# A change to a kernel

A Trainium2 kernel in Tile. Each change is traced through the code before it is run; then its result is given, and at the end why.

## The inputs

From the reference program:

~~~python
kernel_name = 'mk_gps_d1_gnn_r8_efc6e2'
~~~

The reference program's inputs, by name, type and shape:

~~~text
x: float32 [12500, 256]
src: int32 [200000]
dst: int32 [200000]
L0_gnn_Wl0: float32 [256, 256]
L0_gnn_bl0: float32 [256]
L0_gnn_Wr0: float32 [256, 256]
L0_gnn_Wl1: float32 [256, 256]
L0_gnn_bl1: float32 [256]
L0_gnn_Wr1: float32 [256, 256]
L0_gnn_Wl2: float32 [256, 256]
L0_gnn_bl2: float32 [256]
L0_gnn_Wr2: float32 [256, 256]
L0_mix_W_qkv: float32 [256, 384]
L0_mix_W_out: float32 [128, 256]
L0_mix_b_out: float32 [256]
L0_ffn_router_w: float32 [8, 256]
L0_ffn_w1: float32 [8, 256, 256]
L0_ffn_b1: float32 [8, 256]
L0_ffn_w2: float32 [8, 256, 256]
L0_ffn_b2: float32 [8, 256]
~~~

## The kernel

This version passes the check below. Parts that the changes do not touch are left out, as marked.

~~~python
import math
from collections import deque
from contextlib import ExitStack
import concourse.bass as bass
import concourse.tile as tile
from concourse import mybir
from concourse._compat import with_exitstack
F32 = mybir.dt.float32
BF = mybir.dt.bfloat16
I32 = mybir.dt.int32
U16 = mybir.dt.uint16
U32 = mybir.dt.uint32
AF = mybir.ActivationFunctionType
OP = mybir.AluOpType
AX = mybir.AxisListType
DVE = mybir.EngineType.DVE
PSUM = bass.MemoryType.PSUM
DRAM = bass.MemoryType.DRAM
P = 128
D = 256
HEADS = 4
HD = 32
NE = 8
EPS = 1e-5
SLOPE = 0.01
G = 4
RING = 16
W = D + 1
AHEAD = 8
MSGS = 32
STOP = object()
@with_exitstack
def gps_kernel(ctx: ExitStack, tc: tile.TileContext, x, src, dst, wlr, bl, wq, wk, wv,
               w_out, b_out, rw, w1, b1, w2, b2, out):
    nc = tc.nc
    N = x.shape[0]
    E = src.shape[0]
    NB = (N + P - 1) // P
    tail = N - (NB - 1) * P
    EP = max(p for p in range(1, P + 1) if E % p == 0)
    EC = E // EP
    NCH = max(c for c in range(1, 6) if EC % c == 0)
    CW = EC // NCH
    NS = (E + NB * (P - 1)) // P
    groups = [(b, min(G, NB - b)) for b in range(0, NB, G)]
    falling = [(max(NB - r - G, 0), min(G, NB - r)) for r in range(0, NB, G)]
    NG = len(groups)
    NC = (NS + P - 1) // P
    FAR = 1 << 21
    def ends_by(r):
        p = 1 - math.sqrt((NB - r) * P / (NB * P)) if r < NB else 1.0
        spread = math.sqrt(E * p * (1 - p)) / P
        return int(E * p / P + r / 2 + 4.5 * math.hypot(spread, math.sqrt(r / 12)) + 2)
    due = [min(ends_by(min(r + G, NB)), NS) for r in range(0, NB, G)]
    consts = ctx.enter_context(tc.tile_pool(name="consts", bufs=1))
    dram = ctx.enter_context(tc.tile_pool(name="dram", bufs=1, space=DRAM))
    edges = dram.tile([E + P, 2], I32, name="edges")
    y_tab = [dram.tile([NB * P, D], F32, name=f"y{i}") for i in range(3)]
    z_tab = [dram.tile([NB * P, D], F32, name=f"z{i}") for i in range(3)]
    q_tab = dram.tile([P, NB * P], F32, name="q_tab")
    def rows(t, b, n):
        return t[b * P:(b + n) * P, :].rearrange("(j p) d -> p j d", p=P)
    def load_x(t, b, n):
        if b + n < NB or tail == P:
            nc.sync.dma_start(t[:, :n, :], rows(x, b, n))
            return
        nc.vector.memset(t, 0.0)
        if n > 1:
            nc.sync.dma_start(t[:, :n - 1, :], rows(x, b, n - 1))
        nc.sync.dma_start(t[:tail, n - 1, :], x[N - tail:N, :])
    def spread(t):
        return bass.AP(tensor=t.tensor, offset=t.offset,
                       ap=[[0, P], [D, t.shape[0]], [1, D]])
    diff = consts.tile([P, P], I32, name="diff")
    nc.gpsimd.iota(diff, pattern=[[1, P]], base=0, channel_multiplier=-1)
    ident = consts.tile([P, P], F32, name="ident")
    nc.vector.tensor_scalar(ident, diff, 0.0, None, op0=OP.is_equal)
    cols = consts.tile([P, P], F32, name="cols")
    nc.gpsimd.iota(cols, pattern=[[1, P]], base=0, channel_multiplier=0,
                   allow_small_or_imprecise_dtypes=True)
    ones = consts.tile([P, P], F32, name="ones")
    nc.vector.memset(ones, 1.0)
    due_sb = consts.tile([1, NG], F32, name="due_sb")
    for g in range(NG):
        nc.gpsimd.memset(due_sb[:, g:g + 1], float(due[g]))
    eps = consts.tile([P, 1], F32, name="eps")
    nc.vector.memset(eps, EPS)
    bl_sb = consts.tile([P, 3, D], F32, name="bl_sb")
    bo_sb = consts.tile([P, 1, D], F32, name="bo_sb")
    cw_sb = consts.tile([P, D], F32, name="cw_sb")
    slot_stack = ctx.enter_context(ExitStack())
    slotp = slot_stack.enter_context(tc.tile_pool(name="slotp", bufs=1, side="right"))
    where = slotp.tile([1, NS], I32, name="where")
    other = slotp.tile([1, 1], I32, name="other")
    src_of = slotp.tile([P, NC * P], I32, name="src_of")
    dst_of = slotp.tile([P, NC * P], F32, name="dst_of")
    def layer_norm(pool, o, t, n):
        st = pool.tile([P, G, nc.vector.BN_STATS_DIM], F32, name="st")
        mv = pool.tile([P, G, nc.vector.BN_AGGR_DIM], F32, name="mv")
        for j in range(n):
            nc.vector.bn_stats(st[:, j, :], t[:, j, :])
            nc.vector.bn_aggr(mv[:, j, :], st[:, j, :])
        rs = pool.tile([P, G], F32, name="rs")
        nc.scalar.activation(rs[:, :n], mv[:, :n, 1], AF.Sqrt, bias=eps)
        nc.vector.reciprocal(rs[:, :n], rs[:, :n])
        for j in range(n):
            nc.vector.tensor_scalar(o[:, j, :], t[:, j, :], mv[:, j, 0:1], rs[:, j:j + 1],
                                    op0=OP.subtract, op1=OP.mult)
    def linear(psum, bufs, pool, layer, w, hT, b, n):
        for j in range(n):
            if j % 2 == 0:
                yz = pool.tile([P, 2, 2 * D], F32, name="yz")
            p = psum.tile([P, 2 * D], F32, name="p_mm", tag="p_mm", bufs=bufs)
            for k in range(2):
                nc.tensor.matmul(p, hT[:, k, j * P:(j + 1) * P], w[:, k, :],
                                 start=(k == 0), stop=(k == 1))
            nc.scalar.copy(yz[:, j % 2, :D], p[:, :D])
            nc.vector.tensor_add(yz[:, j % 2, D:], p[:, D:], bl_sb[:, layer, :])
            if j % 2 == 1 or j == n - 1:
                m = j % 2 + 1
                nc.sync.dma_start(rows(y_tab[layer], b + j + 1 - m, m), yz[:, :m, :D])
                nc.sync.dma_start(rows(z_tab[layer], b + j + 1 - m, m), yz[:, :m, D:])
            yield
    with ExitStack() as first:
        keep = first.enter_context(tc.tile_pool(name="keep", bufs=1))
        sort = first.enter_context(tc.tile_pool(name="sort", bufs=1))
        work = first.enter_context(tc.tile_pool(name="work", bufs=2))
        psum = first.enter_context(tc.tile_pool(name="psum1", bufs=1, space=PSUM))
        blk = sort.tile([EP, EC], BF, name="blk")
        val = sort.tile([EP, EC, 2], I32, name="val")
        def blocks_of(o, t, lo):
            nc.vector.tensor_scalar(lo, t, P - 1, None, op0=OP.bitwise_and)
            nc.vector.tensor_scalar(t, t, 7, None, op0=OP.logical_shift_right)
            nc.vector.tensor_scalar(o, t, float(NB), None, op0=OP.min)
            nc.vector.scalar_tensor_tensor(t, o, float(P), lo, op0=OP.mult, op1=OP.add)
        for c in range(NCH):
            s = slice(c * CW, (c + 1) * CW)
            dst_i = work.tile([EP, CW], I32, name="dst_i", tag="t0")
            nc.sync.dma_start(dst_i, dst.rearrange("(p c) -> p c", p=EP)[:, s])
            src_i = work.tile([EP, CW], I32, name="src_i", tag="t1")
            nc.scalar.dma_start(src_i, src.rearrange("(p c) -> p c", p=EP)[:, s])
            lo = work.tile([EP, CW], I32, name="lo", tag="t2", bufs=1)
# ... lines 143 to 145 left out
        fill = sort.tile([P, 2], I32, name="fill")
# ... lines 147 to 151 left out
        nxt_i = sort.tile([EP, 1], I32, name="nxt_i")
        nc.vector.memset(nxt_i, FAR)
        nc.sync.dma_start(nxt_i[:EP - 1], dst.rearrange("(p c) -> p c", p=EP)[1:, 0:1])
        nxt = sort.tile([EP, 1], BF, name="nxt")
        nxt_lo = sort.tile([EP, 1], I32, name="nxt_lo")
        blocks_of(nxt, nxt_i, nxt_lo)
        falls = sort.tile([EP, NCH + 1], F32, name="falls")
        for c in range(NCH):
            s = slice(c * CW, min((c + 1) * CW, EC - 1))
            less = work.tile([EP, CW], BF, name="less", tag="eq")
# ... lines 162 to 165 left out
        fall = sort.tile([EP, 1], F32, name="fall")
        nc.vector.tensor_reduce(fall, falls, AX.X, OP.max)
        p_fall = psum.tile([1, 1], F32, name="p_fall", tag="p_sm")
        nc.tensor.matmul(p_fall, fall, ones[:EP, 0:1], start=True, stop=True)
        fall_i = sort.tile([1, 1], I32, name="fall_i")
# ... lines 171 to 173 left out
        def place_all():
            n_of = sort.tile([EP, NCH, NB + 1], F32, name="n_of")
            for c in range(NCH):
                for b in range(NB + 1):
                    eq = work.tile([EP, CW], BF, name="eq0", tag="eq")
# ... lines 179 to 181 left out
            n_all = sort.tile([EP, NB + 1], F32, name="n_all")
# ... lines 183 to 186 left out
            upper = sort.tile([P, P], F32, name="upper")
            nc.vector.tensor_scalar(upper, diff, 0.0, None, op0=OP.is_gt)
            p_tot = psum.tile([P, NB + 1], F32, name="p_tot", tag="p_sm")
            nc.tensor.matmul(p_tot, ones[:EP, :], n_all, start=True, stop=True)
            ends = sort.tile([EP, NB + 1], F32, name="ends_e")
            nc.vector.tensor_tensor_scan(ends, ones[:EP, :NB + 1], p_tot[:EP], 0.0,
                                         op0=OP.mult, op1=OP.add)
            base = [sort.tile([EP, NB + 1], F32, name=f"base{c}") for c in range(NCH)]
            nc.vector.tensor_sub(base[0], ends, p_tot[:EP])
            nc.vector.tensor_scalar(base[0], base[0], -1.0, None, op0=OP.add)
            p_ear = psum.tile([P, NB + 1], F32, name="p_ear", tag="p_sm")
# ... lines 198 to 201 left out
            ones_w = sort.tile([EP, CW], U16, name="ones_w")
            nc.vector.memset(ones_w, 1)
            for c in range(NCH):
                s = slice(c * CW, (c + 1) * CW)
                pos = work.tile([EP, CW], F32, name="pos", tag="t0")
                nc.vector.memset(pos, 0.0)
                for b in range(NB + 1):
                    eq = work.tile([EP, CW], U16, name="eq", tag="eq")
                    nc.vector.tensor_scalar(eq, blk[:, s], float(b), None, op0=OP.is_equal)
                    run = work.tile([EP, CW], F32, name="run", tag="t1")
# ... lines 212 to 214 left out
                at = work.tile([EP, CW], I32, name="at", tag="t2", bufs=1)
# ... lines 216 to 228 left out
        NK = (E + P - 1) // P
        first_of = sort.tile([P, 1], F32, name="first_of")
        nc.gpsimd.iota(first_of, pattern=[[0, 1]], base=0, channel_multiplier=P,
                       allow_small_or_imprecise_dtypes=True)
        first_r = sort.tile([P, NB + 1], F32, name="first_r")
        nc.gpsimd.iota(first_r, pattern=[[P, NB + 1]], base=0, channel_multiplier=0,
                       allow_small_or_imprecise_dtypes=True)
        KC = (NK + P - 1) // P
        samp_i = sort.tile([P, KC], I32, name="samp_i")
# ... lines 238 to 243 left out
        samp = sort.tile([P, KC], F32, name="samp")
        nc.vector.tensor_copy(samp, samp_i)
        p_lt = psum.tile([P, 1], F32, name="p_lt", tag="p_sm")
        for c in range(KC):
            past = work.tile([P, NB + 1], F32, name="past_s", tag="past_c")
# ... lines 249 to 251 left out
        row0 = sort.tile([NB + 1, 1], F32, name="row0")
        nc.vector.tensor_scalar(row0, p_lt[:NB + 1], -1.0, 0.0, op0=OP.add, op1=OP.max)
        nc.vector.tensor_scalar(row0, row0, float(P), None, op0=OP.mult)
        row_i = sort.tile([NB + 1, 1], I32, name="row_i")
        nc.vector.tensor_copy(row_i, row0)
        near = sort.tile([NB + 1, P, 2], I32, name="near")
# ... lines 258 to 260 left out
        start_c = sort.tile([P, 1], F32, name="start_c")
        nc.vector.memset(start_c, 0.0)
        near_lt = sort.tile([NB + 1, P], F32, name="near_lt")
# ... lines 264 to 266 left out
        turn_i = sort.tile([P, NB + 1], I32, name="turn_i")
        nc.gpsimd.iota(turn_i, pattern=[[1, NB + 1]], base=-NB, channel_multiplier=1)
        turn = sort.tile([P, NB + 1], F32, name="turn")
        nc.vector.tensor_scalar(turn, turn_i, 0.0, None, op0=OP.is_equal)
        p_st = psum.tile([P, NB + 1], F32, name="p_st", tag="p_sm")
        nc.tensor.matmul(p_st, start_c.to_broadcast([P, P]), turn, start=True, stop=True)
        starts = sort.tile([P, NB + 1], F32, name="starts")
        nc.vector.tensor_copy(starts, p_st)
        n_i = sort.tile([P, NB], I32, name="n_i")
# ... lines 276 to 278 left out
        slots = sort.tile([P, NB], F32, name="slots")
        nc.vector.tensor_copy(slots, n_i)
        ends = sort.tile([P, NB], F32, name="ends")
        nc.vector.tensor_tensor_scan(ends, ones[:, :NB], slots, 0.0, op0=OP.mult, op1=OP.add)
        shift = sort.tile([P, NB], F32, name="shift")
# ... lines 284 to 286 left out
        step = sort.tile([P, NB], F32, name="step")
        nc.vector.memset(step[:, NB - 1:], float(FAR))
        nc.vector.tensor_sub(step[:, :NB - 1], shift[:, 1:], shift[:, :NB - 1])
        p_en = psum.tile([P, P], F32, name="p_en", tag="p_sm")
        nc.tensor.transpose(p_en[:NB, :], ends, ident)
        end_c = sort.tile([NB, 1], F32, name="end_c")
        nc.vector.tensor_copy(end_c, p_en[:NB, 0:1])
        for s0 in range(0, NS, 512):
            n = min(512, NS - s0)
            nums = work.tile([NB, 512], F32, name="nums", bufs=1)
            nc.gpsimd.iota(nums, pattern=[[1, 512]], base=s0, channel_multiplier=0,
                           allow_small_or_imprecise_dtypes=True)
            past = work.tile([NB, 512], F32, name="past", bufs=1)
            nc.vector.tensor_scalar(past, nums, end_c, None, op0=OP.is_ge)
            p_blk = psum.tile([1, 512], F32, name="p_blk", tag="p_sm")
# ... lines 302 to 304 left out
        late = sort.tile([1, 2 * NG], F32, name="late")
# ... lines 306 to 314 left out
        any_late = sort.tile([1, 1], F32, name="any_late")
        nc.vector.tensor_reduce(any_late, late, AX.X, OP.max)
        nc.vector.tensor_copy(other, any_late)
        slot_no = sort.tile([P, NC], F32, name="slot_no")
        nc.gpsimd.iota(slot_no, pattern=[[P, NC]], base=0, channel_multiplier=1,
                       allow_small_or_imprecise_dtypes=True)
        for c in range(NC):
            past = work.tile([P, NB], F32, name="past_c")
            nc.vector.tensor_scalar(past, ends, slot_no[:, c:c + 1], None, op0=OP.is_le)
            of = work.tile([P, 2], F32, name="of")
# ... lines 325 to 331 left out
            of_i = work.tile([P, 1], I32, name="of_i")
# ... lines 333 to 335 left out
            got = work.tile([P, P, 2], I32, name="got")
# ... lines 337 to 339 left out
            got_f = work.tile([P, 2, P], F32, name="got_f")
# ... lines 341 to 343 left out
            for t, to in ((0, src_of), (1, dst_of)):
                p_t = psum.tile([P, P], F32, name="p_t", tag="p_mm", bufs=5)
                nc.tensor.transpose(p_t, got_f[:, t, :], ident)
                nc.vector.tensor_copy(to[:, c * P:(c + 1) * P], p_t)
        wlr0 = keep.tile([P, 2, 2 * D], F32, name="wlr0")
        nc.scalar.dma_start(wlr0, wlr[:, 0])
        wq_sb = keep.tile([P, 2, HEADS * HD], F32, name="wq_sb")
        nc.scalar.dma_start(wq_sb, wq)
        wkv_sb = keep.tile([P, 2, 2, HEADS * HD], F32, name="wkv_sb")
        nc.scalar.dma_start(wkv_sb[:, :, 0, :], wk)
        nc.scalar.dma_start(wkv_sb[:, :, 1, :], wv)
        wo_sb = keep.tile([P, D], F32, name="wo_sb")
        nc.scalar.dma_start(wo_sb, w_out)
        key = keep.tile([P, NB, P], F32, name="key")
        value = keep.tile([P, NB, P + 1], F32, name="value")
        nc.vector.memset(value[:, :, P:], 1.0)
        tops = keep.tile([P, NG], F32, name="tops")
        for g, (b, n) in enumerate(groups):
            valid = min(N - b * P, n * P)
            xt = work.tile([P, G, D], F32, name="xt")
            load_x(xt, b, n)
            layer_norm(work, xt, xt, n)
            p_tr = psum.tile([P, 2, G * P], F32, name="p_tr", tag="p_tr")
# ... lines 367 to 370 left out
            xT = work.tile([P, 2, G * P], F32, name="xT")
            nc.scalar.copy(xT[:, :, :n * P], p_tr[:, :, :n * P])
            p_k = psum.tile([P, 2 * D], F32, name="p_k", tag="p_mm", bufs=5)
# ... lines 374 to 377 left out
            p_q = psum.tile([P, 2 * D], F32, name="p_q", tag="p_mm", bufs=5)
# ... lines 379 to 381 left out
            qT = work.tile([P, G * P], F32, name="qT")
            nc.scalar.activation(qT[:, :n * P], p_q[:, :n * P], AF.Copy, scale=HD ** -0.5)
            nc.scalar.dma_start(q_tab[:, b * P:(b + n) * P], qT[:, :n * P])
            for j in range(n):
                p_kv = psum.tile([P, 2, P], F32, name="p_kv", tag="p_mm", bufs=5)
# ... lines 387 to 393 left out
        top = keep.tile([P, 1], F32, name="top")
        nc.vector.reduce_max(top, tops, axis=AX.X)
        p_top = psum.tile([P, P], F32, name="p_top", tag="p_sm")
        nc.tensor.transpose(p_top, top.to_broadcast([P, P]), ident)
        top_r = keep.tile([P, 1, P], F32, name="top_r")
        nc.vector.tensor_copy(top_r[:, 0, :], p_top)
        p_ctx = psum.tile([P, P + 1], F32, name="p_ctx", tag="p_sm")
# ... lines 401 to 410 left out
        rsum = keep.tile([P, 1], F32, name="rsum")
        nc.vector.reciprocal(rsum, p_ctx[:, P:])
        ctx_bd = keep.tile([P, P], F32, name="ctx_bd")
# ... lines 414 to 417 left out
        p_ct = psum.tile([P, P], F32, name="p_ct", tag="p_sm")
        nc.tensor.transpose(p_ct, ctx_bd, ident)
        ctx_t = keep.tile([P, P], F32, name="ctx_t")
        nc.vector.tensor_copy(ctx_t, p_ct)
        p_cw = psum.tile([P, D], F32, name="p_cw", tag="p_sm")
        nc.tensor.matmul(p_cw, ctx_t, wo_sb, start=True, stop=True)
        nc.vector.tensor_copy(cw_sb, p_cw)
    def slot(layer, s, at, to_of, msgs, work, psum):
        w = W if layer == 0 else D
        msg = msgs[s % len(msgs)]
        nc.gpsimd.indirect_dma_start(
            out=msg[:, :D], out_offset=None, in_=y_tab[layer],
            in_offset=bass.IndirectOffsetOnAxis(ap=src_of[:, s:s + 1], axis=0))
        hot = work.tile([P, P], F32, name="hot", bufs=4)
        nc.vector.tensor_scalar(hot, cols, dst_of[:, s:s + 1], None, op0=OP.is_equal)
        p = psum.tile([P, W], F32, name="p_agg", bufs=2)
        nc.tensor.matmul(p[:, :w], hot, msg[:, :w], start=True, stop=True)
        to = to_of[:, bass.ds(at, w)]
        nc.vector.tensor_add(to, to, p[:, :w])
    def addresses(s, n, held):
        _, at = nc.values_load_multi_w_load_instructions(
            where[0:1, s:min(s + AHEAD, n)], engines=[DVE], min_val=0,
            max_val=(held - 1) * W, skip_runtime_bounds_check_because="clamped above")
        return at
    def finish(layer, b, n, sums, inv, work):
        r0 = NB - b - n
        if layer == 0:
            nc.vector.tensor_scalar(inv[:, r0:r0 + n], sums[:, :n, D], 1.0, None, op0=OP.max)
            nc.vector.reciprocal(inv[:, r0:r0 + n], inv[:, r0:r0 + n])
        h = work.tile([P, G, D], F32, name="h")
        nc.sync.dma_start(h[:, :n, :], rows(z_tab[layer], b, n))
        for j in range(n):
            i = n - 1 - j
            nc.vector.scalar_tensor_tensor(h[:, j, :], sums[:, i, :D],
                                           inv[:, r0 + i:r0 + i + 1], h[:, j, :],
                                           op0=OP.mult, op1=OP.add)
        nc.vector.memset(sums if layer == 0 else sums[:, :n, :D], 0.0)
        if layer == 2:
            nc.sync.dma_start(rows(z_tab[2], b, n), h[:, :n, :])
            return None
        nc.vector.scalar_tensor_tensor(h[:, :n, :], h[:, :n, :], SLOPE, h[:, :n, :],
                                       op0=OP.mult, op1=OP.max)
        return h
    def products(layer, b, n, h, wlr12, work, psum):
        hT = work.tile([P, 2, G * P], F32, name="hT")
        for k in range(2):
            p_tr = psum.tile([P, G * P], F32, name="p_tr2", tag="p_tr", bufs=1)
            for j in range(n):
                nc.tensor.transpose(p_tr[:, j * P:(j + 1) * P], h[:, j, k * P:(k + 1) * P], ident)
            nc.scalar.copy(hT[:, k, :n * P], p_tr[:, :n * P])
            yield
        yield from linear(psum, 2, work, layer + 1, wlr12[:, layer], hT, b, n)
    def softmaxed(b, n, e):
        work, psum = e.work, e.psum
        xt = work.tile([P, G, D], F32, name="x3")
        load_x(xt, b, n)
        o = work.tile([P, G, D], F32, name="o3")
        nc.sync.dma_start(o[:, :n, :], rows(z_tab[2], b, n))
        qT = work.tile([P, G * P], F32, name="q3")
        nc.sync.dma_start(qT[:, :n * P], q_tab[:, b * P:(b + n) * P])
        yield
        nc.vector.tensor_add(xt[:, :n, :], xt[:, :n, :], bo_sb.to_broadcast([P, n, D]))
        low = work.tile([P, G], F32, name="low")
        nc.vector.tensor_reduce(low[:, :n], o[:, :n, :], AX.X, OP.max, negate=True)
        tot = work.tile([P, G], F32, name="tot")
        for j in range(n):
            ex = work.tile([P, D], F32, name="ex", bufs=1)
# ... lines 485 to 487 left out
        yield
        nc.vector.tensor_sub(low[:, :n], low[:, :n], tot[:, :n])
        for j in range(n):
            p_mix = psum.tile([P, D], F32, name="p_mix", tag="p_sm")
            nc.tensor.matmul(p_mix, qT[:, j * P:(j + 1) * P], cw_sb, start=True, stop=True)
            nc.vector.scalar_tensor_tensor(o[:, j, :], o[:, j, :], low[:, j:j + 1], p_mix,
                                           op0=OP.add, op1=OP.add)
        nc.vector.tensor_add(xt[:, :n, :], xt[:, :n, :], o[:, :n, :])
        yield
        layer_norm(work, o, xt, n)
        yield
        tT = work.tile([P, 2, G * P], F32, name="tT")
        for k in range(2):
            p_tr = psum.tile([P, G * P], F32, name="p_tr3", tag="p_tr", bufs=1)
# ... lines 502 to 504 left out
        nc.vector.tensor_add(xt[:, :n, :], xt[:, :n, :], o[:, :n, :])
        yield
        p_r = psum.tile([P, G, NE], F32, name="p_r", tag="p_sm")
# ... lines 508 to 511 left out
        lg = work.tile([P, G, NE], F32, name="lg")
        nc.vector.tensor_copy(lg[:, :n], p_r[:, :n])
        mx = work.tile([P, G, 1], F32, name="mx")
# ... lines 515 to 517 left out
        yield
        v8 = work.tile([P, G, NE], F32, name="v8")
        i8 = work.tile([P, G, NE], U32, name="i8")
# ... lines 521 to 523 left out
        i8f = work.tile([P, G, NE], F32, name="i8f")
        nc.vector.tensor_copy(i8f[:, :n], i8[:, :n])
        den = work.tile([P, G, 1], F32, name="den")
# ... lines 527 to 529 left out
        comb = work.tile([P, G, NE], F32, name="comb")
        pick = work.tile([P, G, NE], F32, name="pick")
# ... lines 532 to 538 left out
        yield
        p_c = psum.tile([G * NE, P], F32, name="p_c", tag="p_sm")
        nc.tensor.transpose(p_c[:n * NE], comb[:, :n].rearrange("p j e -> p (j e)"), ident)
        combT = work.tile([G * NE, P], F32, name="combT")
        nc.vector.tensor_copy(combT[:n * NE], p_c[:n * NE])
        for j in range(n):
            p_b = psum.tile([P, D], F32, name="p_b", tag="p_sm")
            nc.tensor.matmul(p_b, combT[:n * NE], e.b2[:n * NE, j, :], start=True, stop=True)
            nc.vector.tensor_add(xt[:, j, :], xt[:, j, :], p_b)
        e.made[b] = xt, tT, comb
    def experts(b, n, e):
        work, psum = e.work, e.psum
        xt, tT, comb = e.made.pop(b)
        for i in range(NE):
            hT = work.tile([P, 2, G * P], F32, name="hT3")
            for m in range(2):
                p_h = psum.tile([P, G * P], F32, name="p_h", tag="p_mm", bufs=2)
                for k in range(2):
                    nc.tensor.matmul(p_h[:, :n * P], e.w1[:, i, k, m * P:(m + 1) * P],
                                     tT[:, k, :n * P], start=(k == 0), stop=(k == 1))
                nc.scalar.activation(hT[:, m, :n * P], p_h[:, :n * P], AF.Gelu,
                                     bias=e.b1[:, i, m:m + 1])
                yield
            for j in range(n):
                p_y = psum.tile([P, D], F32, name="p_y", bufs=2)
                for m in range(2):
                    nc.tensor.matmul(p_y, hT[:, m, j * P:(j + 1) * P], e.w2[:, i, m, :],
                                     start=(m == 0), stop=(m == 1))
                nc.vector.scalar_tensor_tensor(xt[:, j, :], p_y, comb[:, j, i:i + 1], xt[:, j, :],
                                               op0=OP.mult, op1=OP.add)
                if j % 2 == 1 or j == n - 1:
                    yield
        if b + n < NB or tail == P:
            nc.sync.dma_start(rows(out, b, n), xt[:, :n, :])
        else:
            if n > 1:
                nc.sync.dma_start(rows(out, b, n - 1), xt[:, :n - 1, :])
            nc.sync.dma_start(out[N - tail:N, :], xt[:tail, n - 1, :])
    class Experts:
        def __init__(self, big, work, psum):
            self.work, self.psum, self.made = work, psum, {}
            self.w1 = big.tile([P, NE, 2, D], F32, name="w1_sb")
            self.w2 = big.tile([P, NE, 2, D], F32, name="w2_sb")
            self.rw = big.tile([P, 2, NE], F32, name="rw_sb")
            nc.scalar.dma_start(self.rw, rw)
            self.b1 = big.tile([P, NE, 2], F32, name="b1_sb")
            nc.scalar.dma_start(self.b1, b1)
            self.b2 = big.tile([G * NE, G, D], F32, name="b2_sb")
            nc.vector.memset(self.b2, 0.0)
            for j in range(G):
                nc.scalar.dma_start(self.b2[j * NE:(j + 1) * NE, j, :], b2)
            for e in range(NE):
                nc.scalar.dma_start(self.w1[:, e], w1[:, e])
                nc.scalar.dma_start(self.w2[:, e], w2[:, e])
    def open_pool(stack, name, **kw):
        return stack.enter_context(tc.tile_pool(name=name, **{"bufs": 1, **kw}))
    def take_messages(lists, n):
        msgs = [lists.tile([P, W], F32, name=f"msg{i}") for i in range(n)]
        for msg in msgs:
            nc.vector.memset(msg[:, D:], 1.0)
        return msgs
    def one_by_one():
        with ExitStack() as stack:
            aggp = open_pool(stack, "agg")
            agg = aggp.tile([P, NB * W], F32, name="agg")
            aggv = agg.rearrange("p (b w) -> p b w", w=W)
            inv = aggp.tile([P, NB], F32, name="inv")
            nc.vector.memset(agg, 0.0)
            nc.vector.tensor_scalar(where, where, float(W), None, op0=OP.mult)
            with ExitStack() as inner:
                lists = open_pool(inner, "lists")
                work = open_pool(inner, "work2", bufs=2)
                psum = open_pool(inner, "psum2", space=PSUM)
                wlr12 = lists.tile([P, 2, 2, 2 * D], F32, name="wlr12")
                nc.sync.dma_start(wlr12, wlr[:, 1:])
                msgs = take_messages(lists, 8)
                for layer in range(3):
                    for s in range(NS):
                        if s % AHEAD == 0:
                            at = addresses(s, NS, NB)
                        slot(layer, s, at[s % AHEAD], agg, msgs, work, psum)
                    for b, n in falling:
                        r0 = NB - b - n
                        h = finish(layer, b, n, aggv[:, r0:r0 + n], inv, work)
                        if layer < 2:
                            for _ in products(layer, b, n, h, wlr12, work, psum):
                                pass
            with ExitStack() as inner:
                e = Experts(open_pool(inner, "big"), open_pool(inner, "work3", bufs=2),
                            open_pool(inner, "psum3", space=PSUM))
                for b, n in falling:
                    for _ in softmaxed(b, n, e):
                        pass
                    for _ in experts(b, n, e):
                        pass
    def on_the_way():
        with ExitStack() as stack:
            lists = open_pool(stack, "lists_w")
            work = open_pool(stack, "work_w", bufs=2)
            psum = open_pool(stack, "psum_w", space=PSUM)
            ring = lists.tile([P, RING * W], F32, name="ring")
            rings = ring.rearrange("p (b w) -> p b w", w=W)
            inv = lists.tile([P, NB], F32, name="inv_w")
            nc.vector.memset(ring, 0.0)
            nc.vector.tensor_scalar(where, where, RING - 1, None, op0=OP.bitwise_and)
            nc.vector.tensor_scalar(where, where, float(W), None, op0=OP.mult)
            wlr12 = lists.tile([P, 2, 2, 2 * D], F32, name="wlr12_w")
            nc.sync.dma_start(wlr12, wlr[:, 1:])
            msgs = take_messages(lists, MSGS)
            e = Experts(lists, work, psum)
            for layer in range(3):
                heads, tails, credit = deque(), deque(), 0.0
                def advance():
                    if layer < 2:
                        if heads and next(heads[0], STOP) is STOP:
                            heads.popleft()
                        return
                    if tails and next(tails[0], STOP) is STOP:
                        tails.popleft()
                    if heads and len(tails) < 2:
                        if next(heads[0][0], STOP) is STOP:
                            tails.append(experts(*heads.popleft()[1], e))
                g = 0
                for s in range(due[-1]):
                    if s % AHEAD == 0:
                        at = addresses(s, due[-1], RING)
                    slot(layer, s, at[s % AHEAD], ring, msgs, work, psum)
                    while g < NG and due[g] == s + 1:
                        b, n = falling[g]
                        i = (g * G) % RING
                        h = finish(layer, b, n, rings[:, i:i + n], inv, work)
                        heads.append(products(layer, b, n, h, wlr12, work, psum) if layer < 2
                                     else (softmaxed(b, n, e), (b, n)))
                        g += 1
                    advance()
                while heads or tails:
                    advance()
# ... lines 676 to 680 left out
    slot_stack.close()
def arrange(i):
    import numpy as np
    a = {k: np.asarray(v) for k, v in i.items()}
    def halves(w):
        return np.ascontiguousarray(np.swapaxes(w.reshape(2, P, *w.shape[1:]), 0, 1))
    gnn = [[a[f"L0_gnn_{t}{n}"] for t in ("Wl", "bl", "Wr")] for n in range(3)]
# ... lines 688 to 707 left out
def kernel(**inputs):
    import concourse.bacc as bacc
    from concourse.bass_utils import run_bass_kernel_spmd
    arrays = arrange(inputs)
    nc = bacc.Bacc("TRN2", target_bir_lowering=False, num_devices=1)
    args = [nc.dram_tensor(f"in_{k}", v.shape, mybir.dt.from_np(v.dtype), kind="ExternalInput").ap()
            for k, v in arrays.items()]
    out = nc.dram_tensor("out", arrays["x"].shape, F32, kind="ExternalOutput").ap()
    with tile.TileContext(nc) as tc:
        gps_kernel(tc, *args, out)
    r = run_bass_kernel_spmd(nc, [{f"in_{k}": v for k, v in arrays.items()}], core_ids=[0])
    return r.results[0]["out"]
~~~

## The check

Each version is built for the chip and then run in the instruction-level simulator with its race detector on. The run must end, and the outputs must be finite and agree with the reference within bounds. A version can fail by a data race, a semaphore race, a deadlock, NaN or inf, wrong values, a read of memory that it has not written, or a refusal by the build. The simulator fills memory that was never written with NaN and refuses most reads of bytes that still belong to an earlier tile. Tile gives a tile its slot at its first write; tiles of one tag take their slots in the order in which the code first writes them, while other ready work may be reordered; a deadlock over slots is found when the kernel is built.

## Change 1, to the kernel above

~~~diff
--- before.py
+++ after.py
@@ -28,7 +28,7 @@
 W = D + 1
 AHEAD = 8
 MSGS = 32
-STOP = object()
+SHARE = (1.2, 1.2, 1.05)
 @with_exitstack
 def gps_kernel(ctx: ExitStack, tc: tile.TileContext, x, src, dst, wlr, bl, wq, wk, wv,
                w_out, b_out, rw, w1, b1, w2, b2, out):
@@ -107,6 +107,14 @@
             nc.vector.tensor_scalar(o[:, j, :], t[:, j, :], mv[:, j, 0:1], rs[:, j:j + 1],
                                     op0=OP.subtract, op1=OP.mult)
     def linear(psum, bufs, pool, layer, w, hT, b, n):
+        yz, late = None, None
+        def evict(j, yz, p):
+            nc.scalar.copy(yz[:, j % 2, :D], p[:, :D])
+            nc.vector.tensor_add(yz[:, j % 2, D:], p[:, D:], bl_sb[:, layer, :])
+            if j % 2 == 1 or j == n - 1:
+                m = j % 2 + 1
+                nc.sync.dma_start(rows(y_tab[layer], b + j + 1 - m, m), yz[:, :m, :D])
+                nc.sync.dma_start(rows(z_tab[layer], b + j + 1 - m, m), yz[:, :m, D:])
         for j in range(n):
             if j % 2 == 0:
                 yz = pool.tile([P, 2, 2 * D], F32, name="yz")
@@ -114,13 +122,12 @@
             for k in range(2):
                 nc.tensor.matmul(p, hT[:, k, j * P:(j + 1) * P], w[:, k, :],
                                  start=(k == 0), stop=(k == 1))
-            nc.scalar.copy(yz[:, j % 2, :D], p[:, :D])
-            nc.vector.tensor_add(yz[:, j % 2, D:], p[:, D:], bl_sb[:, layer, :])
-            if j % 2 == 1 or j == n - 1:
-                m = j % 2 + 1
-                nc.sync.dma_start(rows(y_tab[layer], b + j + 1 - m, m), yz[:, :m, :D])
-                nc.sync.dma_start(rows(z_tab[layer], b + j + 1 - m, m), yz[:, :m, D:])
-            yield
+            if late:
+                evict(*late)
+            late = j, yz, p
+            yield 1.75
+        evict(*late)
+        yield 0.0
     with ExitStack() as first:
         keep = first.enter_context(tc.tile_pool(name="keep", bufs=1))
         sort = first.enter_context(tc.tile_pool(name="sort", bufs=1))
@@ -439,13 +446,11 @@
             where[0:1, s:min(s + AHEAD, n)], engines=[DVE], min_val=0,
             max_val=(held - 1) * W, skip_runtime_bounds_check_because="clamped above")
         return at
-    def finish(layer, b, n, sums, inv, work):
+    def finish(layer, b, n, sums, inv, work, h):
         r0 = NB - b - n
         if layer == 0:
             nc.vector.tensor_scalar(inv[:, r0:r0 + n], sums[:, :n, D], 1.0, None, op0=OP.max)
             nc.vector.reciprocal(inv[:, r0:r0 + n], inv[:, r0:r0 + n])
-        h = work.tile([P, G, D], F32, name="h")
-        nc.sync.dma_start(h[:, :n, :], rows(z_tab[layer], b, n))
         for j in range(n):
             i = n - 1 - j
             nc.vector.scalar_tensor_tensor(h[:, j, :], sums[:, i, :D],
@@ -465,7 +470,7 @@
             for j in range(n):
                 nc.tensor.transpose(p_tr[:, j * P:(j + 1) * P], h[:, j, k * P:(k + 1) * P], ident)
             nc.scalar.copy(hT[:, k, :n * P], p_tr[:, :n * P])
-            yield
+            yield 0.9
         yield from linear(psum, 2, work, layer + 1, wlr12[:, layer], hT, b, n)
     def softmaxed(b, n, e):
         work, psum = e.work, e.psum
@@ -475,8 +480,10 @@
         nc.sync.dma_start(o[:, :n, :], rows(z_tab[2], b, n))
         qT = work.tile([P, G * P], F32, name="q3")
         nc.sync.dma_start(qT[:, :n * P], q_tab[:, b * P:(b + n) * P])
-        yield
+        yield 0.0
+        yield 0.0
         nc.vector.tensor_add(xt[:, :n, :], xt[:, :n, :], bo_sb.to_broadcast([P, n, D]))
+        yield 0.0
         low = work.tile([P, G], F32, name="low")
         nc.vector.tensor_reduce(low[:, :n], o[:, :n, :], AX.X, OP.max, negate=True)
         tot = work.tile([P, G], F32, name="tot")
@@ -485,48 +492,69 @@
             nc.scalar.activation(ex, o[:, j, :], AF.Exp, bias=low[:, j:j + 1],
                                  accum_out=tot[:, j:j + 1])
         nc.scalar.activation(tot[:, :n], tot[:, :n], AF.Ln)
-        yield
-        nc.vector.tensor_sub(low[:, :n], low[:, :n], tot[:, :n])
+        p_mix = None
+        for j in range(n + 1):
+            if j:
+                if j == 1:
+                    yield 0.0
+                    nc.vector.tensor_sub(low[:, :n], low[:, :n], tot[:, :n])
+                i = j - 1
+                nc.vector.scalar_tensor_tensor(o[:, i, :], o[:, i, :], low[:, i:i + 1], p_mix,
+                                               op0=OP.add, op1=OP.add)
+            if j < n:
+                p_mix = psum.tile([P, D], F32, name="p_mix", tag="p_sm")
+                nc.tensor.matmul(p_mix, qT[:, j * P:(j + 1) * P], cw_sb, start=True, stop=True)
+                yield 0.45
+        nc.vector.tensor_add(xt[:, :n, :], xt[:, :n, :], o[:, :n, :])
+        yield 0.0
+        st = work.tile([P, G, nc.vector.BN_STATS_DIM], F32, name="st")
+        mv = work.tile([P, G, nc.vector.BN_AGGR_DIM], F32, name="mv")
         for j in range(n):
-            p_mix = psum.tile([P, D], F32, name="p_mix", tag="p_sm")
-            nc.tensor.matmul(p_mix, qT[:, j * P:(j + 1) * P], cw_sb, start=True, stop=True)
-            nc.vector.scalar_tensor_tensor(o[:, j, :], o[:, j, :], low[:, j:j + 1], p_mix,
-                                           op0=OP.add, op1=OP.add)
-        nc.vector.tensor_add(xt[:, :n, :], xt[:, :n, :], o[:, :n, :])
-        yield
-        layer_norm(work, o, xt, n)
-        yield
+            nc.vector.bn_stats(st[:, j, :], xt[:, j, :])
+            nc.vector.bn_aggr(mv[:, j, :], st[:, j, :])
+        rs = work.tile([P, G], F32, name="rs")
+        nc.scalar.activation(rs[:, :n], mv[:, :n, 1], AF.Sqrt, bias=eps)
+        yield 0.0
+        nc.vector.reciprocal(rs[:, :n], rs[:, :n])
+        for j in range(n):
+            nc.vector.tensor_scalar(o[:, j, :], xt[:, j, :], mv[:, j, 0:1], rs[:, j:j + 1],
+                                    op0=OP.subtract, op1=OP.mult)
+        yield 0.0
         tT = work.tile([P, 2, G * P], F32, name="tT")
         for k in range(2):
             p_tr = psum.tile([P, G * P], F32, name="p_tr3", tag="p_tr", bufs=1)
             for j in range(n):
                 nc.tensor.transpose(p_tr[:, j * P:(j + 1) * P], o[:, j, k * P:(k + 1) * P], ident)
             nc.scalar.copy(tT[:, k, :n * P], p_tr[:, :n * P])
+            yield 0.9
         nc.vector.tensor_add(xt[:, :n, :], xt[:, :n, :], o[:, :n, :])
-        yield
+        yield 0.0
         p_r = psum.tile([P, G, NE], F32, name="p_r", tag="p_sm")
         for j in range(n):
             for k in range(2):
                 nc.tensor.matmul(p_r[:, j, :], tT[:, k, j * P:(j + 1) * P], e.rw[:, k, :],
                                  start=(k == 0), stop=(k == 1))
+        yield 2.0
         lg = work.tile([P, G, NE], F32, name="lg")
         nc.vector.tensor_copy(lg[:, :n], p_r[:, :n])
         mx = work.tile([P, G, 1], F32, name="mx")
         nc.vector.tensor_reduce(mx[:, :n, 0], lg[:, :n], AX.X, OP.max)
         nc.vector.tensor_sub(lg[:, :n], lg[:, :n], mx[:, :n].to_broadcast([P, n, NE]))
         nc.scalar.activation(lg[:, :n], lg[:, :n], AF.Exp)
-        yield
+        yield 0.0
         v8 = work.tile([P, G, NE], F32, name="v8")
         i8 = work.tile([P, G, NE], U32, name="i8")
         for j in range(n):
             nc.vector.max(v8[:, j, :], lg[:, j, :])
             nc.vector.max_index(i8[:, j, :], v8[:, j, :], lg[:, j, :])
+        yield 0.0
         i8f = work.tile([P, G, NE], F32, name="i8f")
         nc.vector.tensor_copy(i8f[:, :n], i8[:, :n])
         den = work.tile([P, G, 1], F32, name="den")
         nc.vector.tensor_add(den[:, :n], v8[:, :n, 0:1], v8[:, :n, 1:2])
         nc.vector.reciprocal(den[:, :n], den[:, :n])
         nc.vector.tensor_mul(v8[:, :n, 0:2], v8[:, :n, 0:2], den[:, :n].to_broadcast([P, n, 2]))
+        yield 0.0
         comb = work.tile([P, G, NE], F32, name="comb")
         pick = work.tile([P, G, NE], F32, name="pick")
         nums = cols[:, :NE].rearrange("p (o e) -> p o e", o=1)
@@ -536,47 +564,109 @@
             nc.vector.tensor_mul(t[:, :n], t[:, :n],
                                  v8[:, :n, i:i + 1].to_broadcast([P, n, NE]))
         nc.vector.tensor_add(comb[:, :n], comb[:, :n], pick[:, :n])
-        yield
         p_c = psum.tile([G * NE, P], F32, name="p_c", tag="p_sm")
         nc.tensor.transpose(p_c[:n * NE], comb[:, :n].rearrange("p j e -> p (j e)"), ident)
+        yield 0.3
         combT = work.tile([G * NE, P], F32, name="combT")
         nc.vector.tensor_copy(combT[:n * NE], p_c[:n * NE])
-        for j in range(n):
-            p_b = psum.tile([P, D], F32, name="p_b", tag="p_sm")
-            nc.tensor.matmul(p_b, combT[:n * NE], e.b2[:n * NE, j, :], start=True, stop=True)
-            nc.vector.tensor_add(xt[:, j, :], xt[:, j, :], p_b)
-        e.made[b] = xt, tT, comb
-    def experts(b, n, e):
-        work, psum = e.work, e.psum
-        xt, tT, comb = e.made.pop(b)
-        for i in range(NE):
-            hT = work.tile([P, 2, G * P], F32, name="hT3")
-            for m in range(2):
-                p_h = psum.tile([P, G * P], F32, name="p_h", tag="p_mm", bufs=2)
-                for k in range(2):
-                    nc.tensor.matmul(p_h[:, :n * P], e.w1[:, i, k, m * P:(m + 1) * P],
-                                     tT[:, k, :n * P], start=(k == 0), stop=(k == 1))
-                nc.scalar.activation(hT[:, m, :n * P], p_h[:, :n * P], AF.Gelu,
-                                     bias=e.b1[:, i, m:m + 1])
-                yield
-            for j in range(n):
-                p_y = psum.tile([P, D], F32, name="p_y", bufs=2)
-                for m in range(2):
-                    nc.tensor.matmul(p_y, hT[:, m, j * P:(j + 1) * P], e.w2[:, i, m, :],
-                                     start=(m == 0), stop=(m == 1))
-                nc.vector.scalar_tensor_tensor(xt[:, j, :], p_y, comb[:, j, i:i + 1], xt[:, j, :],
-                                               op0=OP.mult, op1=OP.add)
-                if j % 2 == 1 or j == n - 1:
-                    yield
+        p_b = None
+        for j in range(n + 1):
+            if j:
+                nc.vector.tensor_add(xt[:, j - 1, :], xt[:, j - 1, :], p_b)
+            if j < n:
+                p_b = psum.tile([P, D], F32, name="p_b", tag="p_sm")
+                nc.tensor.matmul(p_b, combT[:n * NE], e.b2[:n * NE, j, :], start=True, stop=True)
+                yield 0.45
+        e.made.append((b, n, xt, tT, comb))
+        yield 0.0
+    def store(b, n, xt):
         if b + n < NB or tail == P:
             nc.sync.dma_start(rows(out, b, n), xt[:, :n, :])
         else:
             if n > 1:
                 nc.sync.dma_start(rows(out, b, n - 1), xt[:, :n - 1, :])
             nc.sync.dma_start(out[N - tail:N, :], xt[:tail, n - 1, :])
+    def expert_steps(e):
+        work, psum = e.work, e.psum
+        before, late, head = [], [], None
+        def go_on():
+            nonlocal head
+            if head is None and e.ready and not e.made:
+                head = softmaxed(*e.ready.popleft(), e)
+            if head is None:
+                return -1.0
+            cost = next(head, None)
+            if cost is None:
+                head = None
+                return 0.0
+            return cost
+        def weigh():
+            while late:
+                p, xt, comb, i, j0, m = late.pop(0)
+                for j in range(j0, j0 + m):
+                    nc.vector.scalar_tensor_tensor(xt[:, j, :], p[:, j - j0, :], comb[:, j, i:i + 1],
+                                                   xt[:, j, :], op0=OP.mult, op1=OP.add)
+        def outer(half):
+            cost = 0.0
+            if before:
+                hT, b, n, xt, comb, i = before[0]
+                j0, m = 2 * half, min(2, n - 2 * half)
+                if m > 0:
+                    p = psum.tile([P, 2, D], F32, name="p_y", bufs=2)
+                    for j in range(j0, j0 + m):
+                        for k in range(2):
+                            nc.tensor.matmul(p[:, j - j0, :], hT[:, k, j * P:(j + 1) * P],
+                                             e.w2[:, i, k, :], start=(k == 0), stop=(k == 1))
+                    late.append((p, xt, comb, i, j0, m))
+                    cost = 0.9 * m
+                if half == 1:
+                    before.pop(0)
+            return cost
+        stored = None
+        while True:
+            while not e.made:
+                cost = go_on()
+                if cost >= 0:
+                    yield cost
+                    continue
+                if before:
+                    for half in range(2):
+                        cost = outer(half)
+                        yield cost
+                        weigh()
+                    store(*stored)
+                    stored = None
+                elif e.last:
+                    return
+                else:
+                    yield -1.0
+            b, n, xt, tT, comb = e.made.popleft()
+            for i in range(NE):
+                hT = work.tile([P, 2, G * P], F32, name="hT3")
+                for m in range(2):
+                    p_h = psum.tile([P, G * P], F32, name="p_h", tag="p_mm", bufs=2)
+                    for k in range(2):
+                        nc.tensor.matmul(p_h[:, :n * P], e.w1[:, i, k, m * P:(m + 1) * P],
+                                         tT[:, k, :n * P], start=(k == 0), stop=(k == 1))
+                    nc.scalar.activation(hT[:, m, :n * P], p_h[:, :n * P], AF.Gelu,
+                                         bias=e.b1[:, i, m:m + 1])
+                    yield 0.43 * n
+                    weigh()
+                    cost = outer(m)
+                    yield cost
+                    weigh()
+                    if i == 0 and m == 1 and stored:
+                        store(*stored)
+                        stored = None
+                    cost = go_on()
+                    if cost > 0:
+                        yield cost
+                before.append((hT, b, n, xt, comb, i))
+            stored = b, n, xt
     class Experts:
         def __init__(self, big, work, psum):
-            self.work, self.psum, self.made = work, psum, {}
+            self.work, self.psum = work, psum
+            self.ready, self.made, self.last = deque(), deque(), False
             self.w1 = big.tile([P, NE, 2, D], F32, name="w1_sb")
             self.w2 = big.tile([P, NE, 2, D], F32, name="w2_sb")
             self.rw = big.tile([P, 2, NE], F32, name="rw_sb")
@@ -619,18 +709,19 @@
                         slot(layer, s, at[s % AHEAD], agg, msgs, work, psum)
                     for b, n in falling:
                         r0 = NB - b - n
-                        h = finish(layer, b, n, aggv[:, r0:r0 + n], inv, work)
+                        h = work.tile([P, G, D], F32, name="h")
+                        nc.sync.dma_start(h[:, :n, :], rows(z_tab[layer], b, n))
+                        finish(layer, b, n, aggv[:, r0:r0 + n], inv, work, h)
                         if layer < 2:
                             for _ in products(layer, b, n, h, wlr12, work, psum):
                                 pass
             with ExitStack() as inner:
                 e = Experts(open_pool(inner, "big"), open_pool(inner, "work3", bufs=2),
                             open_pool(inner, "psum3", space=PSUM))
-                for b, n in falling:
-                    for _ in softmaxed(b, n, e):
-                        pass
-                    for _ in experts(b, n, e):
-                        pass
+                e.ready.extend(falling)
+                e.last = True
+                for _ in expert_steps(e):
+                    pass
     def on_the_way():
         with ExitStack() as stack:
             lists = open_pool(stack, "lists_w")
@@ -646,33 +737,69 @@
             nc.sync.dma_start(wlr12, wlr[:, 1:])
             msgs = take_messages(lists, MSGS)
             e = Experts(lists, work, psum)
+            stack.enter_context(tc.manual_schedule())
+            last = due[-1]
             for layer in range(3):
-                heads, tails, credit = deque(), deque(), 0.0
-                def advance():
+                w = W if layer == 0 else D
+                hots, sums, zs, jobs = {}, {}, {}, deque()
+                at = ()
+                def make_hot(s):
+                    hot = work.tile([P, P], F32, name="hot", bufs=6)
+                    nc.vector.tensor_scalar(hot, cols, dst_of[:, s:s + 1], None, op0=OP.is_equal)
+                    hots[s] = hot
+                def add(s):
+                    nonlocal at
+                    if s % AHEAD == 0:
+                        at = addresses(s, last, RING)
+                    to = ring[:, bass.ds(at[s % AHEAD], w)]
+                    nc.vector.tensor_add(to, to, sums.pop(s)[:, :w])
+                def complete(g):
+                    b, n = falling[g]
+                    i = (g * G) % RING
+                    h = finish(layer, b, n, rings[:, i:i + n], inv, work, zs.pop(g))
                     if layer < 2:
-                        if heads and next(heads[0], STOP) is STOP:
-                            heads.popleft()
-                        return
-                    if tails and next(tails[0], STOP) is STOP:
-                        tails.popleft()
-                    if heads and len(tails) < 2:
-                        if next(heads[0][0], STOP) is STOP:
-                            tails.append(experts(*heads.popleft()[1], e))
-                g = 0
-                for s in range(due[-1]):
-                    if s % AHEAD == 0:
-                        at = addresses(s, due[-1], RING)
-                    slot(layer, s, at[s % AHEAD], ring, msgs, work, psum)
-                    while g < NG and due[g] == s + 1:
-                        b, n = falling[g]
-                        i = (g * G) % RING
-                        h = finish(layer, b, n, rings[:, i:i + n], inv, work)
-                        heads.append(products(layer, b, n, h, wlr12, work, psum) if layer < 2
-                                     else (softmaxed(b, n, e), (b, n)))
+                        jobs.append(products(layer, b, n, h, wlr12, work, psum))
+                    else:
+                        e.ready.append((b, n))
+                if layer == 2:
+                    jobs.append(expert_steps(e))
+                credit, g = 0.0, 0
+                for s in range(2):
+                    make_hot(s)
+                for s in range(last + 2):
+                    if s < last:
+                        nc.gpsimd.indirect_dma_start(
+                            out=msgs[s % MSGS][:, :D], out_offset=None, in_=y_tab[layer],
+                            in_offset=bass.IndirectOffsetOnAxis(ap=src_of[:, s:s + 1], axis=0))
+                        if s + 2 < last:
+                            make_hot(s + 2)
+                        p = psum.tile([P, W], F32, name="p_agg", bufs=2)
+                        nc.tensor.matmul(p[:, :w], hots.pop(s), msgs[s % MSGS][:, :w],
+                                         start=True, stop=True)
+                        sums[s] = p
+                    if 1 <= s <= last:
+                        add(s - 1)
+                    for i, d in enumerate(due):
+                        if d - 12 == s or (s == 0 and d < 12):
+                            b, n = falling[i]
+                            zs[i] = work.tile([P, G, D], F32, name="h", bufs=3)
+                            nc.sync.dma_start(zs[i][:, :n, :], rows(z_tab[layer], b, n))
+                    while g < NG and due[g] + 1 == s:
+                        complete(g)
                         g += 1
-                    advance()
-                while heads or tails:
-                    advance()
+                    credit = min(credit + SHARE[layer], 4.0)
+                    while jobs and credit > 0:
+                        cost = next(jobs[0], None)
+                        if cost is None:
+                            jobs.popleft()
+                        elif cost < 0:
+                            break
+                        else:
+                            credit -= cost
+                e.last = True
+                while jobs:
+                    if next(jobs[0], None) is None:
+                        jobs.popleft()
     with tc.If(nc.values_load(other[0:1, 0:1], min_val=0, max_val=1,
                               skip_runtime_bounds_check_because="a flag") > 0) as chosen:
         one_by_one()
~~~

### Trace

1. The hunks, in order.
- `STOP` gives way to `SHARE`, build-time floats.
- `linear`: eviction of block j moves after the matmuls of j+1; tags `p_mm` (bufs 5 or 2), `yz` (bufs 2).
- `finish`: `h` and its load from `z_tab` move to the callers.
- `products`: yields carry costs.
- `softmaxed`: more yields; `p_mix` and `p_b` loops skewed; layer norm inlined; tag `p_sm` (bufs 1) held across yields.
- `store`, `expert_steps` replace `experts`; `p_y` becomes [P, 2, D]; `hT3` bufs 2.
- `Experts`: `ready`, `made`, `last`.
- `one_by_one`: loads `h` itself, drains `expert_steps`.
- `on_the_way`: `tc.manual_schedule()`; `hot` bufs 6; `p_agg` read one trip late; `h` bufs 3, loaded 12 slots early; `complete` at `due[g] + 1`; `e.last = True`.

2. Left out: parts of `arrange`, `place_all` and `softmaxed`, and the clamp of `where`. What `manual_schedule` does the Trainium skill does not say; the steps take written order as queue order.

3. `linear`, n = 4, `p_mm` bufs 2. The order is p0; p1, evict 0; p2, evict 1; p3, evict 2; evict 3. p2 needs the slot of p0, whose readers came a trip earlier. `late = j, yz, p` carries the right `yz`: evict 1 gets the first tile although j = 2 has rebound the name. For n = 1 the final `evict(*late)` stores m = 1. Two PSUM slots suffice.

4. PSUM in `psum_w`: `p_agg` 257 × 4 = 1028 B, 2 banks; `p_tr` 1; `p_mm` 2; `p_sm` 1; `p_y` 2 × 256 × 4 = 2048 B, one bank each, 2. The total is 8, as before.

5. Two groups in one `p_y` bank: does the second `start` spoil the first? The Trainium skill (PSUM — Partial Sum Buffer) states that a first matmul clears written-bits over the bank but leaves data. Group j0 finishes k = 0, 1 before j0+1 starts, and gets no later matmul. `weigh` reads only `p[:, j - j0, :]` for m written halves, after all four matmuls. The sums survive.

6. `p_sm` with one slot. `p_mix`: j = 0 writes; j = 1 subtracts `tot` from `low`, reads p_mix 0 into `o[:, 0]`, then allocates the next; j = n reads the last. `p_r` is read into `lg`, `p_c` into `combT`, each before the next `p_sm` tile. Only one `head` exists and nothing else in the loop uses the tag. Each operation takes one PSUM input.

7. `p_agg` bufs 2: trip s writes p(s), then `add(s - 1)`; p(s+1) takes the slot of p(s−1), already read. Trip `last` adds `last - 1`; trip `last + 1` adds nothing. `add(0)` loads `at` for slots 0..7, `add(8)` for 8..15; `min(s + AHEAD, n)` bounds the end. At most 3 `hot` tiles are live of 6. `msgs[s % 32]` was last read 32 trips earlier.

8. Ring timing. `complete(g)` now runs at s = due[g] + 1, after `add(due[g])`, one slot later than before. Could that add land on ring positions being cleared? It would have to belong to group g+4, which wraps onto `(g * G) % 16`. `ends_by` adds 4.5 deviations plus 2 to an end of group g, far short of four groups where blocks hold many slots. The flag lines that bound this are left out. For the last group, due = `last`, reached at s = `last + 1`, inside `range(last + 2)`. Equal `due` values are taken by the `while`.

9. `h` slots in layers 0 and 1. A tile lives from due − 12 until the transposes in `products`, the first 1.8 credits of its job. A job costs 1.8 + 4 × 1.75 = 8.8, about 7.3 trips at 1.2. By `ends_by`, p grows fastest at late r, so the closest dues are the early ones. With gap d, loads lead by 12/d groups. For d ≥ 8 at most zs[g] (in use), zs[g+1], zs[g+2] are live, which is 3. A fourth would need gaps near 4 to 6, and the `r / 2` and spread terms add to each early gap. A slot deadlock is possible only for a sparse graph, and no number shows one.

10. `z_tab[layer]` readers. `jobs` drain fully at the end of each layer, so all stores of `z_tab[layer + 1]` and `y_tab[layer + 1]` are written before the next layer's gathers and prefetches. In layer 2, the prefetch of group g reads rows before `finish` overwrites them, and `softmaxed` starts only after `e.ready.append`. `finish` updates `h` in place, so ignoring its return in `one_by_one` is harmless.

11. `e.last`. `e = Experts(...)` is made once, outside the layer loop. `e.last = True` stands at the indent of `for s in range(last + 2)`, inside `for layer in range(3)`, so it is set at the end of layer 0 and never reset. Does layer 2 survive that? At layer 2, `jobs.append(expert_steps(e))`. Trip s = 0: credit = 1.05, `next(jobs[0], None)` starts the generator. `e.made` is empty. `go_on`: `e.ready` is empty, since `complete(0)` needs s = due[0] + 1 ≥ 1; `head is None` returns −1.0. `before` is empty, so `elif e.last: return` fires. `cost is None`, `jobs.popleft()`.

12. Consequence. No line appends `expert_steps` again. Later `complete(g)` calls fill `e.ready`, which nobody drains; the closing `while jobs` finds nothing. In `on_the_way` no `softmaxed`, no expert matmul and no `store` is traced, so `out` has no writer on that branch. `w1_sb` and `w2_sb` are loaded and unread, which blocks nothing.

13. Which branch runs? `other > 0` chooses `one_by_one`; `other` is the maximum of `late`, and the `due` margins of 4.5 deviations are built so that `late` is 0 on drawn inputs. The `Else` lines are left out, but `on_the_way` has no other printed caller, and it is the path the margins serve.

14. `one_by_one`, briefly. It has its own `e` with `ready` filled first. The first `softmaxed` runs in `while not e.made`; the next advances 16 steps during group A's experts and finishes in the same loop, where `cost >= 0` continues without flushing `before`. Once `made` holds B, `head` stays unexhausted, with only its end left. The third `softmaxed` starts at B's second `go_on`, after `weigh` and `store` of A at i = 0, m = 1, so the two `x3` slots suffice. `hT3` of expert i−1 is read by both `outer` halves during expert i, before expert i+1 takes its slot. The build is not stopped here.

15. Weighing. A slot deadlock on `h` (step 9) and the ring shift (step 8) are possible at most. The early return of step 11 is certain at trace time. The kernel should build and end, with `out` never stored on the expected branch. No instruction reads `out`, so no read fault arises; the unwritten output should hold the NaN fill, and the finite check should fail.

Verdict before the run: it produces NaN or inf (chance of passing: 5 in 100).

### Result

The version produced NaN or inf.

~~~text
output 0 (12500, 256): relative error nan (under 2e-2 is asked for); farthest at (0, 0): nan for -9.732139587402344; 3200000 of 3200000 elements are not finite
~~~

## Trying a fix

Steps 11 and 12 found it. The message's 3200000 of 3200000 non-finite elements equal 12500 × 256, the whole of `out`: `e.last = True`, already set after layer 0, ends `expert_steps` before any group is ready, so no `store` writes it. Only layer 2 may set it.

~~~diff
--- before.py
+++ after.py
@@ -797,5 +797,5 @@
                         else:
                             credit -= cost
-                e.last = True
+                e.last = layer == 2
                 while jobs:
                     if next(jobs[0], None) is None:
~~~

The flag stays False through layer 2's slots, so the generator yields -1.0 until groups arrive, and the closing drain finishes and stores them. Newly traced in `on_the_way`: `softmaxed` and the experts. PSUM still totals 8 banks. A head of 20 or 24 yields outlasts 16 calls, so a third `x3` load follows the store. The `h` slots already built in layers 0 and 1. SBUF space and the ring margin remain risks, both small. Chance of passing: 85 in 100.

The patched version passed the check.

The pass confirms that the flag line alone cures the fault; the patched version was not run on a chip. The two versions differ only inside `on_the_way`, so that branch ran. The patch adds no order and gives up no part of the change. `one_by_one` sets its flag after filling `e.ready` and needs no mending. SBUF space and the ring margin hold on these inputs; other inputs and the `one_by_one` branch stay unproven.

## Why change 1 failed

The rule comes from the code of `expert_steps`: the generator is queued only once, so it may return only when no group can still arrive; until then, when it has nothing to do, it must reach `yield -1.0` and stay queued. Before the change no flag was needed, since each group's `softmaxed` generator was made when that group was complete, and its `experts` generator when that one ended. A chip would be harmed too, since the failing branch holds no store to `out`.

The trace in hindsight. Steps 11 and 12 decided it, with the right cause. Step 14 is false in "advances 16 steps": the first of the 16 `go_on` calls only exhausts the previous `head`, so the next `softmaxed` advances 15 of its 24 yields.

Step 13 rested on the left-out `Else` lines; the two results bear out its choice of branch. Steps 8 and 9 rested on left-out flag lines and on `due` values that were not worked out, step 2 on a guess about `manual_schedule`.

The failing version built and ended, which settles step 9's slot deadlock on `h` for these inputs. The patched version keeps both `bufs=3` for `h` and step 8's `due[g] + 1`, and passes.

To carry over. When a change adds a stop flag to an object made outside a loop and sets it inside the loop, run by hand the first step of the generator that reads it on a later pass, with its queues still empty. Then confirm that each branch still traces a store to the output.
